# A change to a kernel

A Trainium2 kernel in Tile for eight cores. Each change is traced through the code before it is run; then its result is given, and at the end why.

## The inputs

From the reference program:

~~~python
kernel_name = 'mk_vit_tower_d1_tok_img768_r4_1944f4'
~~~

The reference program's inputs, by name, type and shape, before any split over the cores:

~~~text
x: bfloat16 [32, 3, 96, 96]
L0_tok_ln1_g: bfloat16 [768]
L0_tok_ln1_b: bfloat16 [768]
L0_tok_Wl: bfloat16 [768, 192]
L0_tok_bl: bfloat16 [192]
L0_tok_ln2_g: bfloat16 [192]
L0_tok_ln2_b: bfloat16 [192]
L0_attn_W_qkv: bfloat16 [192, 576]
L0_attn_b_qkv: bfloat16 [576]
L0_attn_W_out: bfloat16 [192, 192]
L0_attn_b_out: bfloat16 [192]
L0_ffn_w_router: bfloat16 [192, 8]
L0_ffn_wi: bfloat16 [8, 192, 768]
L0_ffn_wo: bfloat16 [8, 768, 192]
~~~

## The kernel

This version passes the check below.

~~~python
import ml_dtypes
import numpy as np
from concourse import mybir
from concourse.libnrt import PhysicalAddress, get_dma_mask_from_physical, logical_to_physical_core_id
BF = mybir.dt.bfloat16
F32 = mybir.dt.float32
ACT = mybir.ActivationFunctionType
ALU = mybir.AluOpType
AX = mybir.AxisListType
EPS = 1e-5
NEG = -30000.0
def input_shard_spec():
    return {"x": (("core_a", "core_b", "hbm"), None, None, None)}
class Consts:
    def __init__(self):
        self.cols, self.at, self.n = [], {}, 0
    def add(self, name, a):
        full = np.zeros((128, a.shape[1]), np.float32)
        full[: a.shape[0]] = a
        self.at[name] = (self.n, a.shape[0], a.shape[1])
        self.n += a.shape[1]
        self.cols.append(full)
    def array(self):
        return np.concatenate(self.cols, axis=1)
def make_consts():
    c = Consts()
    c.add("ident", np.eye(128))
    a = np.zeros((100, 36))
    pos = np.zeros((100, 72))
    for i in range(2):
        for q in range(36):
            a[64 * i + q, q + 1 :] = NEG
            pos[64 * i + q, 36 * i + q] = 1
    c.add("aneg", a)
    c.add("aneg3", np.concatenate([np.tile(a, (1, 3)), np.zeros((100, 20))], axis=1))
    c.add("pos", pos)
    sel = np.zeros((24, 8, 128))
    for g in range(8):
        for j in range(3):
            sel[3 * g + j, g, 36 * j : 36 * j + 36] = -1
    c.add("sel", sel.reshape(24, 1024))
    o = np.zeros((108, 2, 128))
    for p in range(108):
        j = p // 36
        for par in range(2):
            o[p, par, 48 * par + 16 * j : 48 * par + 16 * j + 16] = 1
    c.add("oblk", o.reshape(108, 256))
    c.add("tri", np.triu(np.ones((72, 72))))
    c.add("trs", np.triu(np.ones((72, 72)), 1))
    c.add("ones", np.ones((128, 96)))
    c.add("iota", np.tile(np.repeat(np.arange(1, 46), 8), (72, 1)))
    return c
def kernel(tc, ins, outs):
    nc = tc.nc
    out = outs[0]
    C = make_consts()
    cdram = nc.inline_tensor(C.array().astype(ml_dtypes.bfloat16), "cbf")
    km = np.zeros((128, 3), np.float32)
    for p in range(112):
        if p % 64 < 48:
            km[p, (p % 64) // 16] = 1
    fdram = nc.inline_tensor(np.concatenate([np.eye(128, dtype=np.float32), km], axis=1), "cf32")
    V, A, G, T, SP = nc.vector, nc.scalar, nc.gpsimd, nc.tensor, nc.sync
    with (
        tc.sbuf_pool(name="w", bufs=1) as wp,
        tc.psum_pool(name="ps", bufs=1) as pp,
    ):
        nbank = [0]
        def bank(i, shape, dt=F32):
            nbank[0] += 1
            return pp.tile(shape, dt, tag=f"b{i}", name=f"ps{nbank[0]}")
        def sb(shape, dt, name):
            return wp.tile(shape, dt, name=name)
        E = mybir.EngineType
        region = tc.manual_schedule(engines={E.PE, E.Activation, E.DVE, E.Pool})
        region.__enter__()
        xt = sb([112, 24, 96], BF, "xt")
        wg = sb([112, 8, 194], BF, "wg")
        fil = sb([128, 512], BF, "fil")
        selt = sb([16, 80], BF, "selt")
        V.memset(selt[:], 0.0)
        V.memset(fil[:].bitcast(F32), 0.0)
        V.memset(xt[32:64].bitcast(F32), 0.0)
        V.memset(wg[32:64].bitcast(F32), 0.0)
        def warm(b, n, cols=512):
            f = bank(b, [128, 512])
            for _ in range(n):
                T.matmul(f[:, 0:cols], fil[:, 0:128], fil[:, 0:cols], start=True, stop=True)
        x = ins["x"]
        Wl = ins["L0_tok_Wl"]
        wl = sb([48, 16, 192], BF, "wl")
        gb = sb([16, 2, 48], BF, "gb")
        wl_src = Wl[:, :].rearrange("(p k c) e -> c p k e", c=3, k=16)
        xv = x[:, :, :, :].rearrange("b c (hp p1) w -> c p1 b hp w", p1=16)
        def ldx(eng, c, b):
            eng.dma_start(out=xt[16 * c : 16 * c + 16, 6 * b : 6 * b + 6, :], in_=xv[c, :, b])
        def ldw(eng, c):
            eng.dma_start(out=wl[16 * c : 16 * c + 16], in_=wl_src[c])
        A.preload_act_table_set("natural_log_exp_and_others")
        G.dma_start(out=gb[:, 0], in_=ins["L0_tok_ln1_g"][:].rearrange("(p k) -> p k", p=16))
        G.affine_select(
            out=selt[:],
            in_=selt[:],
            compare_op=ALU.not_equal,
            fill=1.0,
            base=32,
            pattern=[[-1, 80]],
            channel_multiplier=1,
        )
        for c in range(3):
            ldw(SP, c)
        ldx(G, 0, 0)
        ldx(G, 1, 0)
        G.dma_start(out=gb[:, 1], in_=ins["L0_tok_ln1_b"][:].rearrange("(p k) -> p k", p=16))
        for c, b in ((2, 0), (2, 1), (0, 1), (2, 2), (0, 2), (0, 3), (2, 3)):
            ldx(SP, c, b)
        for c, b in ((1, 1), (1, 2), (1, 3)):
            ldx(G, c, b)
        bl = sb([1, 192], BF, "bl")
        g2 = sb([72, 192], BF, "g2")
        b2 = sb([72, 192], BF, "b2")
        G.dma_start(out=bl[:], in_=ins["L0_tok_bl"][:].rearrange("(o d) -> o d", o=1))
        cb = sb([128, C.n], BF, "cb")
        wr = sb([96, 2, 8], BF, "wr")
        cf = sb([128, 131], F32, "cf")
        wq = sb([97, 2, 576], BF, "wq")
        wo_ = sb([97, 2, 192], BF, "wout")
        SP.dma_start(out=wr[:], in_=ins["L0_ffn_w_router"][:, :].rearrange("(k p) c -> p k c", k=2))
        SP.dma_start(out=wo_[0:96], in_=ins["L0_attn_W_out"][:, :].rearrange("(k p) c -> p k c", k=2))
        SP.dma_start(out=cb[:], in_=cdram[:, :])
        SP.dma_start(out=wq[0:96], in_=ins["L0_attn_W_qkv"][:, :].rearrange("(k p) c -> p k c", k=2))
        SP.dma_start(out=cf[:], in_=fdram[:, :])
        G.dma_start(out=wo_[96:97, 1, :], in_=ins["L0_attn_b_out"][:].rearrange("(o d) -> o d", o=1))
        G.dma_start(out=g2[:], in_=ins["L0_tok_ln2_g"][:].partition_broadcast(72))
        G.dma_start(out=b2[:], in_=ins["L0_tok_ln2_b"][:].partition_broadcast(72))
        G.dma_start(out=wq[96:97, 1, :], in_=ins["L0_attn_b_qkv"][:].rearrange("(o d) -> o d", o=1))
        wi = sb([96, 8, 2, 768], BF, "wi")
        wo = sb([128, 8, 3, 2, 192], BF, "wo")
        for e in range(0, 8, 2):
            SP.dma_start(
                out=wi[:, e : e + 2].rearrange("p e k f -> p (e k) f"),
                in_=ins["L0_ffn_wi"][e : e + 2, :, :].rearrange("e (k p) f -> p (e k) f", k=2),
            )
        for e in range(0, 8, 2):
            SP.dma_start(
                out=wo[:, e : e + 2].rearrange("p e k s d -> p (e k) (s d)"),
                in_=ins["L0_ffn_wo"][e : e + 2, :, :].rearrange("e (k p s) d -> p (e k) (s d)", k=3, s=2),
            )
        def K(name):
            o, r, n = C.at[name]
            return cb[0:r, o : o + n]
        ident = K("ident")
        aneg, aneg3, pos = K("aneg"), K("aneg3"), K("pos")
        sel = K("sel").rearrange("p (g m) -> p g m", g=8)
        oblk = K("oblk").rearrange("p (a b) -> p a b", a=2)
        tri, trs = K("tri"), K("trs")
        o72 = K("ones")[0:72, 0:72]
        iota = K("iota").rearrange("p (c e) -> p c e", e=8)
        identf = cf[:, 0:128]
        kmask = cf[0:128, 128:131]
        eps = sb([128, 1], F32, "eps")
        V.memset(eps[:], EPS)
        on = sb([112, 96], BF, "on")
        V.memset(on[:], 1.0)
        V.memset(wg[0:48, :, 192:193], 1.0)
        V.memset(wg[64:112, :, 192:193], 1.0)
        xn = sb([72, 2, 224], BF, "xn")
        V.memset(xn[:, :, 192:224], 0.0)
        xnT = sb([97, 2, 144], BF, "xnT")
        aT = sb([97, 2, 144], BF, "aT")
        xz = sb([97, 2, 3, 4, 128], BF, "xz")
        vblk = [sb([108, 2, 2, 2, 128], BF, f"vblk{pr}") for pr in range(2)]
        kb = [sb([128, 4, 128], BF, f"kb{hh}") for hh in range(2)]
        wqk = sb([97, 2, 2, 2, 128], BF, "wqk")
        Gt = sb([72, 2, 8, 64], BF, "Gt")
        eo = sb([128, 4, 192], BF, "eo")
        ht = sb([128, 8, 6, 64], BF, "ht")
        every = sb([72, 7, 2, 192], BF, "every")
        def sm(name, shape, dt=F32):
            return wp.tile(shape, dt, name=name)
        def rstd_of(name, var_ap, shape):
            ln, r = sm(name + "l", shape), sm(name + "r", shape)
            A.activation(ln[:], var_ap, ACT.Ln, bias=eps[0:72])
            A.activation(r[:], ln[:], ACT.Exp, scale=-0.5)
            return r
        warm(7, 5)
        gp = bank(0, [48, 16])
        gq = bank(4, [48, 16])
        gbk = gb[:].rearrange("p g (k c) -> p g k c", c=3)
        def spread(dst, which):
            for c in range(3):
                T.matmul(dst[:], selt[:, 32 - 16 * c : 80 - 16 * c], gbk[:, which, :, c], start=(c == 0), stop=(c == 2))
        gs = sb([48, 16], F32, "gs")
        b1s = sb([48, 16], BF, "b1s")
        spread(gp, 0)
        V.tensor_copy(gs[:], gp[:])
        warm(7, 3)
        spread(gq, 1)
        A.copy(b1s[:], gq[:])
        for k in range(8):
            for s in range(2):
                o = wg[64 * s : 64 * s + 48, k, 0:192]
                i, g = wl[:, 8 * s + k], gs[:, 8 * s + k : 8 * s + k + 1]
                who = "VAVVAVVVAVVAVVAV"[2 * k + s]
                if who == "V":
                    V.tensor_scalar(o, i, g, None, ALU.mult)
                else:
                    A.activation(o, i, ACT.Copy, scale=g)
        Bp, cp_ = bank(1, [72, 192]), bank(3, [72, 192])
        for k in range(16):
            T.matmul(Bp[:], b1s[:, k : k + 1].to_broadcast([48, 72]), wl[:, k], start=(k == 0), stop=False)
        T.matmul(Bp[:], on[0:1, 0:72], bl[:], start=False, stop=True)
        for k in range(8):
            T.matmul(cp_[:], on[:, 0:72], wg[:, k, 0:192], start=(k == 0), stop=(k == 7))
        for hf in range(2):
            V.tensor_copy(xt[64:112, 12 * hf : 12 * hf + 12, 0:88], xt[0:48, 12 * hf : 12 * hf + 12, 8:96])
        xw = xt[:].rearrange("p r (w k) -> p (r w) k", k=16)
        y = [bank(i, [72, 193]) for i in (2, 6)]
        e2 = bank(0, [72, 2])
        Br, cs = sb([72, 192], F32, "Br"), sb([72, 192], F32, "cs")
        A.copy(Br[:], Bp[:])
        xsq, xs2 = [], []
        for t in range(2):
            xsq.append(sb([112, 72, 8], F32, f"xsq{t}"))
            xs2.append(sb([112, 72], BF, f"xs2{t}"))
            A.activation(xsq[t][:], xw[:, t::2, 0:8], ACT.Square)
            if t == 0:
                A.copy(cs[:], cp_[:])
        def y_of(t, ks):
            for k in ks:
                T.matmul(y[t][:], xw[:, t::2, k], wg[:, k, 0:193], start=(k == 0), stop=(k == 7))
        def e2_of(t):
            T.matmul(e2[:, t : t + 1], xs2[t][:], on[:, 0:1], start=True, stop=True)
        def red(t):
            with nc.allow_low_precision("partial sums of squares feed a bf16 matmul"):
                V.tensor_reduce(xs2[t][:], xsq[t][:], AX.X, ALU.add)
        def per_t(name, shape, dt=F32):
            return [sb(shape, dt, f"{name}{t}") for t in range(2)]
        nmu, msq, var = per_t("nmu", [72, 1]), per_t("msq", [72, 1]), per_t("var", [72, 1])
        z, yy, u, h, hc = (per_t(n, [72, 192]) for n in ("z", "yy", "u", "h", "hc"))
        lnt, r1, r2, r3w = per_t("lnt", [72, 3]), per_t("r1", [72, 1]), per_t("r2", [72, 1]), per_t("r3w", [72, 96])
        st2, st3 = per_t("st2", [72, 6]), per_t("st3", [72, 6])
        mv2, mv3 = per_t("mv2", [72, 2]), per_t("mv3", [72, 2])
        def mom(t):
            V.tensor_scalar(nmu[t][:], y[t][:, 192:193], -1.0 / 768, None, ALU.mult)
            V.scalar_tensor_tensor(msq[t][:], y[t][:, 192:193], -1.0 / 768, nmu[t][:], ALU.mult, ALU.mult)
        def var_of(t):
            V.scalar_tensor_tensor(var[t][:], e2[:, t : t + 1], 1.0 / 768, msq[t][:], ALU.mult, ALU.subtract)
            A.activation(lnt[t][:, 0:1], var[t][:], ACT.Ln, bias=eps[0:72])
            A.activation(r1[t][:], lnt[t][:, 0:1], ACT.Exp, scale=-0.5)
        def z_of(t):
            V.scalar_tensor_tensor(z[t][:], cs[:], nmu[t][:], y[t][:, 0:192], ALU.mult, ALU.add)
        def yy_of(t):
            V.scalar_tensor_tensor(yy[t][:], z[t][:], r1[t][:], Br[:], ALU.mult, ALU.add)
        def ln2(t):
            V.bn_stats(st2[t][:], yy[t][:])
            V.bn_aggr(mv2[t][:], st2[t][:])
            A.activation(lnt[t][:, 1:2], mv2[t][:, 1:2], ACT.Ln, bias=eps[0:72])
            A.activation(r2[t][:], lnt[t][:, 1:2], ACT.Exp, scale=-0.5)
        def u_of(t):
            V.scalar_tensor_tensor(u[t][:], yy[t][:], mv2[t][:, 0:1], g2[:], ALU.subtract, ALU.mult)
        def h_of(t):
            V.scalar_tensor_tensor(h[t][:], u[t][:], r2[t][:], b2[:], ALU.mult, ALU.add)
        def ln3(t):
            V.bn_stats(st3[t][:], h[t][:])
            V.bn_aggr(mv3[t][:], st3[t][:])
            A.activation(lnt[t][:, 2:3], mv3[t][:, 1:2], ACT.Ln, bias=eps[0:72])
            A.activation(r3w[t][:], lnt[t][:, 2:3].to_broadcast([72, 96]), ACT.Exp, scale=-0.5)
        def hc_of(t):
            V.tensor_scalar(hc[t][:], h[t][:], mv3[t][:, 0:1], None, ALU.subtract)
        y_of(0, range(8))
        red(0)
        mom(0)
        y_of(1, range(4))
        e2_of(0)
        y_of(1, range(4, 8))
        red(1)
        e2_of(1)
        var_of(0)
        z_of(0)
        mom(1)
        var_of(1)
        wrs = bank(5, [96, 8])
        for kc in range(2):
            T.matmul(wrs[:], on[0:96, :], wr[:, kc], start=(kc == 0), stop=(kc == 1))
        woT = bank(4, [96, 2, 2, 98], BF)
        for dh in range(2):
            for kc in range(2):
                r = 96 + kc
                T.transpose(woT[:, dh, kc, 0:r], wo_[0:r, kc, 96 * dh : 96 * dh + 96], ident[0:r, 0:r])
        warm(7, 9)
        wrc = sb([96, 2, 8], F32, "wrc")
        wrp = sb([96, 2, 2, 8], BF, "wrp")
        woTs = sb([96, 2, 2, 98], BF, "woTs")
        wrss = sb([96, 8], F32, "wrss")
        A.copy(wrss[:], wrs[:])
        A.copy(woTs[:, :, 0, 0:96], woT[:, :, 0, 0:96])
        A.copy(woTs[:, :, 1, 0:97], woT[:, :, 1, 0:97])
        G.memset(xnT[96:97, 1, :], 1.0)
        G.memset(aT[96:97, 1, :], 1.0)
        for hh in range(2):
            G.memset(kb[hh][:].bitcast(F32), 0.0)
        for pr in range(2):
            G.memset(vblk[pr][:].bitcast(F32), 0.0)
        G.memset(wqk[:].bitcast(F32), 0.0)
        for kc in range(2):
            r = 96 + kc
            for qk in range(2):
                src = wq[0:r, kc, 192 * qk : 192 * qk + 192].rearrange("p (h a c) -> p h a c", h=2, a=2)
                dst = wqk[0:r, kc, qk].rearrange("p h (a c) -> p h a c", a=2)[:, :, :, 0:48]
                if qk == 0:
                    G.tensor_scalar(dst, src, 0.25, None, ALU.mult)
                else:
                    G.tensor_copy(dst, src)
        G.tensor_scalar(wrss[:], wrss[:], 1.0 / 192, None, ALU.mult)
        G.tensor_tensor(
            out=wrc[:], in0=wr[:], in1=wrss[:].unsqueeze(1).to_broadcast([96, 2, 8]), op=ALU.subtract
        )
        G.tensor_copy(wrp[:, :, 0], wrc[:])
        G.tensor_tensor(out=wrp[:, :, 1], in0=wrc[:], in1=wrp[:, :, 0], op=ALU.subtract)
        G.memset(xz[:].bitcast(F32), 0.0)
        for j in range(3):
            G.memset(xz[96:97, 1, j, :, 36 * j : 36 * j + 36], 1.0)
        yy_of(0)
        z_of(1)
        ln2(0)
        yy_of(1)
        u_of(0)
        ln2(1)
        h_of(0)
        u_of(1)
        ln3(0)
        wrr = bank(5, [97, 2, 2, 8])
        for kc in range(2):
            r = 96 + kc
            for dh in range(2):
                T.matmul(
                    wrr[0:r, kc], woTs[:, dh, kc, 0:r], wrp[:, dh], start=(dh == 0), stop=(dh == 1)
                )
        wrf = sb([97, 2, 2, 8], F32, "wrf")
        wor = sb([97, 2, 2, 8], BF, "wor")
        S = [bank(1 + par, [100, 2, 2, 3, 36]) for par in range(2)]
        for par in range(2):
            T.matmul(
                S[par][:].rearrange("p h t j k -> p (h t j) k"),
                ident[0:100, 0:100],
                aneg.unsqueeze(1).to_broadcast([100, 12, 36]),
                start=True,
                stop=True,
            )
        htp = [bank((0, 4)[t], [96, 3, 72]) for t in range(2)]
        hT = per_t("hT", [96, 2, 72])
        def to_T(t):
            for kc in range(2):
                T.transpose(htp[t][:, kc], hc[t][:, 96 * kc : 96 * kc + 96], identf[0:72, 0:72])
        def to_xnT(t):
            T.matmul(htp[t][:, 2], r3w[t][:], identf[0:72, 0:72], start=True, stop=True)
            V.tensor_tensor(
                out=xnT[0:96, :, t::2],
                in0=hT[t][:],
                in1=htp[t][:, 2].unsqueeze(1).to_broadcast([96, 2, 72]),
                op=ALU.mult,
            )
        h_of(1)
        hc_of(0)
        to_T(0)
        A.copy(hT[0][:], htp[0][:, 0:2])
        ln3(1)
        to_xnT(0)
        hc_of(1)
        to_T(1)
        A.copy(hT[1][:], htp[1][:, 0:2])
        to_xnT(1)
        A.copy(wrf[0:96, 0], wrr[0:96, 0])
        A.copy(wrf[0:97, 1], wrr[0:97, 1])
        for j in range(3):
            G.tensor_copy(
                xz[0:96, :, j, :, 36 * j : 36 * j + 36],
                xnT[0:96].rearrange("p c (i q) -> p c i q", i=4),
            )
        for kc in range(2):
            r = 96 + kc
            G.tensor_tensor(out=wrf[0:r, kc, 0], in0=wrf[0:r, kc, 0], in1=wrf[0:r, kc, 1], op=ALU.add)
            G.tensor_copy(wor[0:r, kc, 0], wrf[0:r, kc, 0])
            G.tensor_tensor(out=wor[0:r, kc, 1], in0=wrf[0:r, kc, 0], in1=wor[0:r, kc, 0], op=ALU.subtract)
        qs = [sb([128, 144], BF, f"qs{hh}") for hh in range(2)]
        kp, qp = bank(7, [128, 2, 144]), bank(3, [128, 2, 144])
        for hh in range(2):
            for dst, qk in ((kp, 1), (qp, 0)):
                for kc in range(2):
                    r = 96 + kc
                    T.matmul(dst[:, hh], wqk[0:r, kc, qk, hh], xnT[0:r, kc], start=(kc == 0), stop=(kc == 1))
        V.tensor_tensor(
            out=kb[0][:, :, 0:108].rearrange("p i (j k) -> p i j k", j=3),
            in0=kp[:, 0].rearrange("p (i k) -> p i k", i=4).unsqueeze(2).to_broadcast([128, 4, 3, 36]),
            in1=kmask.unsqueeze(1).unsqueeze(3).to_broadcast([128, 4, 3, 36]),
            op=ALU.mult,
        )
        A.copy(qs[0][:], qp[:, 0])
        for j in range(3):
            A.activation(
                kb[1][:, :, 36 * j : 36 * j + 36],
                kp[:, 1].rearrange("p (i k) -> p i k", i=4),
                ACT.Copy,
                scale=kmask[:, j : j + 1],
            )
        V.tensor_copy(qs[1][:], qp[:, 1])
        opr = bank(5, [72, 400])
        op = opr[:, 0:384].rearrange("p (t d) -> p t d", t=2)
        raw = opr[:, 384:400].rearrange("p (t e) -> p t e", t=2)
        T.matmul(op[:, 0], identf[0:72, 0:72], h[0][:], start=True, stop=True)
        mx = sb([100, 2, 2, 2, 3], BF, "mx")
        def s_of(hh):
            for im in range(4):
                for par in range(2):
                    t, i, b = im // 2, im % 2, 64 * par
                    T.matmul(
                        S[par][64 * i : 64 * i + 36, hh, t],
                        qs[hh][b : b + 48, 36 * im : 36 * im + 36],
                        kb[hh][b : b + 48, im, 0:108],
                        start=False,
                        stop=True,
                        skip_group_check=True,
                    )
            for par in range(2):
                V.tensor_reduce(mx[:, par, :, hh], S[par][:, hh], AX.X, ALU.max)
        s_of(0)
        T.matmul(op[:, 1], identf[0:72, 0:72], h[1][:], start=False, stop=True, skip_group_check=True)
        s_of(1)
        st_ = [bank((3, 6)[par], [128, 2, 4, 36]) for par in range(2)]
        for par in range(2):
            T.matmul(
                st_[par][:].rearrange("p h (t i) q -> p (h t) (i q)", t=2),
                aneg3,
                pos.unsqueeze(1).to_broadcast([100, 4, 72]),
                start=True,
                stop=True,
            )
        for hh in range(2):
            for im in range(4):
                for par in range(2):
                    b = 64 * par
                    T.matmul(
                        st_[par][:, hh, im],
                        kb[hh][b : b + 48, im],
                        qs[hh][b : b + 48, 36 * im : 36 * im + 36],
                        start=False,
                        stop=True,
                        skip_group_check=True,
                    )
        vps = [bank((7, 0)[pr], [128, 2, 4, 3, 16]) for pr in range(2)]
        for im in range(4):
            for j in range(3):
                for kc in range(2):
                    r = 96 + kc
                    T.matmul(
                        vps[im // 2][:, im % 2, :, j],
                        xz[0:r, kc, j, im],
                        wq[0:r, kc, 384:576].rearrange("p (g j d) -> p g j d", g=4, j=3)[:, :, j],
                        start=(kc == 0),
                        stop=(kc == 1),
                    )
        for pr in range(2):
            for par in range(2):
                base = vblk[pr][:].rearrange("p i h a c -> p (i h) (a c)")
                A.copy(
                    base[:, :, 176 * par : 176 * par + 48],
                    vps[pr][0:108].rearrange("p i (h a) j d -> p (i h) a (j d)", h=2)[:, :, par],
                )
        mxT = sb([24, 100], BF, "mxT")
        tp = bank(1, [24, 100], BF)
        T.transpose(tp[:], mx[:].rearrange("p a t h j -> p (a t h j)"), ident[0:100, 0:100])
        V.tensor_copy(mxT[:], tp[:])
        for t in range(2):
            for kc in range(2):
                T.matmul(
                    raw[:, t], hT[t][:, kc], wrc[:, kc], start=False, stop=True, skip_group_check=True
                )
        pT = [sb([128, 2, 4, 36], BF, f"pT{par}") for par in range(2)]
        for par in range(2):
            for t in range(2):
                for hh in range(2):
                    for i in range(2):
                        T.matmul(
                            st_[par][:, hh, 2 * t + i],
                            sel[:, 4 * par + 2 * t + hh],
                            mxT[:, 64 * i : 64 * i + 36],
                            start=False,
                            stop=True,
                            skip_group_check=True,
                        )
            A.activation(pT[par][:], st_[par][:], ACT.Exp)
        dn, av = bank(2, [128, 2, 144]), bank(1, [128, 2, 144])
        ld, rd = per_t("ld", [96, 144]), per_t("rd", [96, 144])
        for hh in range(2):
            for par in range(2):
                T.matmul(
                    dn[:, hh],
                    oblk[:, par],
                    pT[par][0:108, hh].rearrange("p i q -> p (i q)"),
                    start=(par == 0),
                    stop=(par == 1),
                )
        V.reciprocal(rd[0][:], dn[0:96, 0])
        A.activation(ld[1][:], dn[0:96, 1], ACT.Ln)
        A.activation(rd[1][:], ld[1][:], ACT.Exp, scale=-1.0)
        for hh in range(2):
            for im in range(4):
                for par in range(2):
                    T.matmul(
                        av[:, hh, 36 * im : 36 * im + 36],
                        vblk[im // 2][:, im % 2, hh, par],
                        pT[par][0:108, hh, im],
                        start=(par == 0),
                        stop=(par == 1),
                    )
        for hh in range(2):
            V.tensor_tensor(out=aT[0:96, hh], in0=av[0:96, hh], in1=rd[hh][:], op=ALU.mult)
        for hh in range(2):
            r = 96 + hh
            for t in range(2):
                for pt in range(2):
                    T.matmul(
                        raw[:, t],
                        aT[0:r, hh, t::2],
                        wor[0:r, hh, pt],
                        start=False,
                        stop=True,
                        skip_group_check=True,
                    )
            for t in range(2):
                T.matmul(
                    op[:, t], aT[0:r, hh, t::2], wo_[0:r, hh], start=False, stop=True, skip_group_check=True
                )
        xn2 = per_t("xn2", [72, 192], BF)
        top = sb([72, 2, 8], F32, "top")
        M = sb([72, 2, 2, 8], BF, "M")
        st4, mv4 = sm("st4", [72, 2, 6]), sm("mv4", [72, 2, 2])
        for t in range(2):
            V.max(top[:, t], raw[:, t])
        V.tensor_tensor(
            out=M[:],
            in0=raw.unsqueeze(2).to_broadcast([72, 2, 2, 8]),
            in1=top[:, :, 0:2].unsqueeze(3).to_broadcast([72, 2, 2, 8]),
            op=ALU.is_equal,
        )
        for t in range(2):
            V.bn_stats(st4[:, t], op[:, t])
        for t in range(2):
            V.bn_aggr(mv4[:, t], st4[:, t])
        r4 = rstd_of("r4", mv4[:, :, 1], [72, 2])
        pb = bank(3, [72, 2, 2, 8])
        T.matmul(
            pb[:].rearrange("p t k e -> p t (k e)"),
            tri,
            M[:, 0].rearrange("p k e -> p (k e)").unsqueeze(1).to_broadcast([72, 2, 16]),
            start=True,
            stop=True,
        )
        T.matmul(pb[:, 0], trs, M[:, 1], start=False, stop=True, skip_group_check=True)
        T.matmul(pb[:, 1], tri, M[:, 1], start=False, stop=True, skip_group_check=True)
        for t in range(2):
            T.matmul(
                pb[:, :, 1],
                o72,
                M[:, t, 0].unsqueeze(1).to_broadcast([72, 2, 8]),
                start=False,
                stop=True,
                skip_group_check=True,
            )
        warm(7, 3)
        D = per_t("D", [72, 45, 8], BF)
        G.memset(Gt[:].bitcast(F32), 0.0)
        G.memset(ht[:].bitcast(F32), 0.0)
        G.memset(every[:].bitcast(F32), 0.0)
        pm = sb([72, 2, 2, 8], F32, "pm")
        pf = sb([72, 2, 8], BF, "pf")
        V.tensor_tensor(out=pm[:], in0=pb[:], in1=M[:], op=ALU.mult)
        V.tensor_tensor(out=pf[:], in0=pm[:, :, 0], in1=pm[:, :, 1], op=ALU.add)
        nb, nm = sm("nb", [72, 2]), sm("nm", [72, 2])
        for t in range(2):
            V.tensor_tensor(
                out=D[t][:],
                in0=iota,
                in1=pf[:, t].unsqueeze(1).to_broadcast([72, 45, 8]),
                op=ALU.is_equal,
            )
        V.scalar_tensor_tensor(nb[:], mv4[:, :, 0], -1.0, r4[:], ALU.mult, ALU.mult)
        A.activation(xn2[1][:], op[:, 1], ACT.Identity, bias=nb[:, 1:2], scale=r4[:, 1:2])
        V.tensor_scalar(xn2[0][:], op[:, 0], mv4[:, 0, 0:1], r4[:, 0:1], ALU.subtract, ALU.mult)
        V.scalar_tensor_tensor(nm[:], top[:, :, 0], -1.0, r4[:], ALU.mult, ALU.mult)
        ein = sb([96, 2, 8, 45], BF, "ein")
        eps_ = [bank((0, 6)[kc], [96, 45, 8]) for kc in range(2)]
        for t in range(2):
            for kc in range(2):
                T.matmul(
                    eps_[kc][:], xn2[t][:, 96 * kc : 96 * kc + 96], D[t][:], start=(t == 0), stop=(t == 1)
                )
        warm(7, 1)
        ex, den = sb([72, 2, 8], F32, "ex"), sm("den", [72, 2])
        for t in range(2):
            A.activation(
                ex[:, t],
                raw[:, t],
                ACT.Exp,
                bias=nm[:, t : t + 1],
                scale=r4[:, t : t + 1],
                accum_out=den[:, t : t + 1],
            )
        for eh in range(2):
            for kc in range(2):
                (V.tensor_copy if kc else A.copy)(
                    ein[:, kc, 4 * eh : 4 * eh + 4],
                    eps_[kc][:].rearrange("p c e -> p e c")[:, 4 * eh : 4 * eh + 4],
                )
        rden = sm("rden", [72, 2])
        V.reciprocal(rden[:], den[:])
        gate = sb([72, 2, 8], BF, "gate")
        V.tensor_tensor(out=gate[:], in0=ex[:], in1=rden[:].unsqueeze(2).to_broadcast([72, 2, 8]), op=ALU.mult)
        for t in range(2):
            G.tensor_tensor(
                out=Gt[:, t, :, 0:45],
                in0=D[t][:].rearrange("p c e -> p e c"),
                in1=gate[:, t].unsqueeze(2).to_broadcast([72, 8, 45]),
                op=ALU.mult,
            )
        cT = sb([128, 4, 2, 72], BF, "cT")
        for e in range(8):
            hp = bank((1, 2, 3, 7)[e % 4], [128, 6, 45])
            for f in range(6):
                kk, s = f // 2, f % 2
                for kc in range(2):
                    T.matmul(
                        hp[:, f],
                        wi[:, e, kc, 256 * kk + s : 256 * kk + 256 : 2],
                        ein[:, kc, e],
                        start=(kc == 0),
                        stop=(kc == 1),
                    )
            if e % 2:
                V.tensor_scalar(ht[:, e, :, 0:45], hp[:], 0.0, None, ALU.max)
            else:
                A.activation(ht[:, e, :, 0:45], hp[:], ACT.Relu)
        cp = bank(0, [128, 4, 2, 72], BF)
        for pr in range(4):
            for t in range(2):
                T.transpose(
                    cp[:, pr, t], Gt[:, t, 2 * pr : 2 * pr + 2].rearrange("p e s -> p (e s)"), ident[0:72, 0:72]
                )
        A.copy(cT[:], cp[:])
        zps = [bank((6, 4, 1, 2)[pr], [128, 192]) for pr in range(4)]
        for pr in range(4):
            for f in range(6):
                kk, s = f // 2, f % 2
                for j in range(2):
                    T.matmul(
                        zps[pr][64 * j : 64 * j + 64],
                        ht[:, 2 * pr + j, f],
                        wo[:, 2 * pr + j, kk, s],
                        start=(f == 0),
                        stop=(f == 5),
                        skip_group_check=True,
                    )
            (A.copy if pr % 2 else V.tensor_copy)(eo[:, pr], zps[pr][:])
        res = sb([72, 2, 192], BF, "res")
        for pr in range(4):
            for t in range(2):
                T.matmul(op[:, t], cT[:, pr, t], eo[:, pr], start=False, stop=True, skip_group_check=True)
        A.copy(res[:], op)
        region.__exit__(None, None, None)
        with tc.collective(replica_groups=[list(range(8))], shared_outs=[every[:]], sems=1) as cc:
            for arm in tc.SwitchCoreId([mybir.EngineType.Pool], n=128):
                rank = arm.logical % 8
                total = 0
                if rank == 0:
                    cc.wait_entry_barrier(synchronizes=[every[:]])
                    for r in range(1, 8):
                        src = logical_to_physical_core_id(arm.logical - rank + r)
                        total += bin(get_dma_mask_from_physical(src, arm.pa.phys)).count("1")
                    cc.wait_inc(cc.sems[0], total, acquire=[every[:]])
                else:
                    dst = PhysicalAddress.from_phys(logical_to_physical_core_id(arm.logical - rank))
                    cc.remote_dma(
                        every[:, rank - 1],
                        res[:],
                        remote_sem=cc.sems[0],
                        pid=dst.pnc,
                        routing_id=dst.rid,
                        dma_engine_mask=get_dma_mask_from_physical(arm.pa.phys, dst.phys),
                    )
        ov = out[:, :, :].rearrange("(r i) n d -> r (i n d)", r=8).rearrange("r (p f) -> p r f", p=72)
        SP.dma_start(out=ov[:, 0], in_=res[:].rearrange("p t d -> p (t d)"))
        SP.dma_start(out=ov[:, 1:8], in_=every[:].rearrange("p r t d -> p r (t d)"))
~~~

## The check

Each version is built for the chip and then run in the instruction-level simulator with its race detector on. The run must end, and the outputs must be finite and agree with the reference within bounds. A version can fail by a data race, a semaphore race, a deadlock, NaN or inf, wrong values, a read of memory that it has not written, or a refusal by the build. The simulator fills memory that was never written with NaN and refuses most reads of bytes that still belong to an earlier tile. Tile gives a tile its slot at its first write; tiles of one tag take their slots in the order in which the code first writes them, while other ready work may be reordered; a deadlock over slots is found when the kernel is built.

## Change 1, to the kernel above

~~~diff
--- before.py
+++ after.py
@@ -164,14 +164,13 @@
         V.memset(on[:], 1.0)
         V.memset(wg[0:48, :, 192:193], 1.0)
         V.memset(wg[64:112, :, 192:193], 1.0)
-        xn = sb([72, 2, 224], BF, "xn")
-        V.memset(xn[:, :, 192:224], 0.0)
         xnT = sb([97, 2, 144], BF, "xnT")
         aT = sb([97, 2, 144], BF, "aT")
         xz = sb([97, 2, 3, 4, 128], BF, "xz")
         vblk = [sb([108, 2, 2, 2, 128], BF, f"vblk{pr}") for pr in range(2)]
         kb = [sb([128, 4, 128], BF, f"kb{hh}") for hh in range(2)]
         wqk = sb([97, 2, 2, 2, 128], BF, "wqk")
+        wkm = sb([97, 2, 512], BF, "wkm")
         Gt = sb([72, 2, 8, 64], BF, "Gt")
         eo = sb([128, 4, 192], BF, "eo")
         ht = sb([128, 8, 6, 64], BF, "ht")
@@ -196,8 +195,9 @@
         V.tensor_copy(gs[:], gp[:])
         warm(7, 3)
         spread(gq, 1)
-        A.copy(b1s[:], gq[:])
         for k in range(8):
+            if k == 4:
+                V.tensor_copy(b1s[:], gq[:])
             for s in range(2):
                 o = wg[64 * s : 64 * s + 48, k, 0:192]
                 i, g = wl[:, 8 * s + k], gs[:, 8 * s + k : 8 * s + k + 1]
@@ -218,14 +218,13 @@
         y = [bank(i, [72, 193]) for i in (2, 6)]
         e2 = bank(0, [72, 2])
         Br, cs = sb([72, 192], F32, "Br"), sb([72, 192], F32, "cs")
-        A.copy(Br[:], Bp[:])
         xsq, xs2 = [], []
         for t in range(2):
             xsq.append(sb([112, 72, 8], F32, f"xsq{t}"))
             xs2.append(sb([112, 72], BF, f"xs2{t}"))
             A.activation(xsq[t][:], xw[:, t::2, 0:8], ACT.Square)
-            if t == 0:
-                A.copy(cs[:], cp_[:])
+        A.copy(cs[:], cp_[:])
+        A.copy(Br[:], Bp[:])
         def y_of(t, ks):
             for k in ks:
                 T.matmul(y[t][:], xw[:, t::2, k], wg[:, k, 0:193], start=(k == 0), stop=(k == 7))
@@ -241,9 +240,13 @@
         lnt, r1, r2, r3w = per_t("lnt", [72, 3]), per_t("r1", [72, 1]), per_t("r2", [72, 1]), per_t("r3w", [72, 96])
         st2, st3 = per_t("st2", [72, 6]), per_t("st3", [72, 6])
         mv2, mv3 = per_t("mv2", [72, 2]), per_t("mv3", [72, 2])
+        def nmu_of(t):
+            V.tensor_scalar(nmu[t][:], y[t][:, 192:193], -1.0 / 768, None, ALU.mult)
+        def msq_of(t):
+            V.scalar_tensor_tensor(msq[t][:], y[t][:, 192:193], -1.0 / 768, nmu[t][:], ALU.mult, ALU.mult)
         def mom(t):
-            V.tensor_scalar(nmu[t][:], y[t][:, 192:193], -1.0 / 768, None, ALU.mult)
-            V.scalar_tensor_tensor(msq[t][:], y[t][:, 192:193], -1.0 / 768, nmu[t][:], ALU.mult, ALU.mult)
+            nmu_of(t)
+            msq_of(t)
         def var_of(t):
             V.scalar_tensor_tensor(var[t][:], e2[:, t : t + 1], 1.0 / 768, msq[t][:], ALU.mult, ALU.subtract)
             A.activation(lnt[t][:, 0:1], var[t][:], ACT.Ln, bias=eps[0:72])
@@ -254,6 +257,7 @@
             V.scalar_tensor_tensor(yy[t][:], z[t][:], r1[t][:], Br[:], ALU.mult, ALU.add)
         def ln2(t):
             V.bn_stats(st2[t][:], yy[t][:])
+        def ln2b(t):
             V.bn_aggr(mv2[t][:], st2[t][:])
             A.activation(lnt[t][:, 1:2], mv2[t][:, 1:2], ACT.Ln, bias=eps[0:72])
             A.activation(r2[t][:], lnt[t][:, 1:2], ACT.Exp, scale=-0.5)
@@ -263,11 +267,12 @@
             V.scalar_tensor_tensor(h[t][:], u[t][:], r2[t][:], b2[:], ALU.mult, ALU.add)
         def ln3(t):
             V.bn_stats(st3[t][:], h[t][:])
+        def ln3b(t):
             V.bn_aggr(mv3[t][:], st3[t][:])
             A.activation(lnt[t][:, 2:3], mv3[t][:, 1:2], ACT.Ln, bias=eps[0:72])
             A.activation(r3w[t][:], lnt[t][:, 2:3].to_broadcast([72, 96]), ACT.Exp, scale=-0.5)
         def hc_of(t):
-            V.tensor_scalar(hc[t][:], h[t][:], mv3[t][:, 0:1], None, ALU.subtract)
+            (V if t else G).tensor_scalar(hc[t][:], h[t][:], mv3[t][:, 0:1], None, ALU.subtract)
         y_of(0, range(8))
         red(0)
         mom(0)
@@ -275,10 +280,13 @@
         e2_of(0)
         y_of(1, range(4, 8))
         red(1)
+        var_of(0)
         e2_of(1)
-        var_of(0)
         z_of(0)
-        mom(1)
+        nmu_of(1)
+        yy_of(0)
+        msq_of(1)
+        z_of(1)
         var_of(1)
         wrs = bank(5, [96, 8])
         for kc in range(2):
@@ -288,7 +296,7 @@
             for kc in range(2):
                 r = 96 + kc
                 T.transpose(woT[:, dh, kc, 0:r], wo_[0:r, kc, 96 * dh : 96 * dh + 96], ident[0:r, 0:r])
-        warm(7, 9)
+        warm(7, 11)
         wrc = sb([96, 2, 8], F32, "wrc")
         wrp = sb([96, 2, 2, 8], BF, "wrp")
         woTs = sb([96, 2, 2, 98], BF, "woTs")
@@ -302,9 +310,17 @@
             G.memset(kb[hh][:].bitcast(F32), 0.0)
         for pr in range(2):
             G.memset(vblk[pr][:].bitcast(F32), 0.0)
+        G.memset(xz[:].bitcast(F32), 0.0)
+        for j in range(3):
+            G.memset(xz[96:97, 1, j, :, 36 * j : 36 * j + 36], 1.0)
         G.memset(wqk[:].bitcast(F32), 0.0)
+        G.memset(wkm[:].bitcast(F32), 0.0)
         for kc in range(2):
             r = 96 + kc
+            src = wq[0:r, kc, 288:384].rearrange("p (a j c) -> p a j c", a=2, j=3)
+            for a in range(2):
+                dst = wkm[0:r, kc, 64 * a : 64 * a + 432].rearrange("p (j x) -> p j x", x=144)[:, :, 0:16]
+                G.tensor_copy(dst, src[:, a])
             for qk in range(2):
                 src = wq[0:r, kc, 192 * qk : 192 * qk + 192].rearrange("p (h a c) -> p h a c", h=2, a=2)
                 dst = wqk[0:r, kc, qk].rearrange("p h (a c) -> p h a c", a=2)[:, :, :, 0:48]
@@ -318,16 +334,13 @@
         )
         G.tensor_copy(wrp[:, :, 0], wrc[:])
         G.tensor_tensor(out=wrp[:, :, 1], in0=wrc[:], in1=wrp[:, :, 0], op=ALU.subtract)
-        G.memset(xz[:].bitcast(F32), 0.0)
-        for j in range(3):
-            G.memset(xz[96:97, 1, j, :, 36 * j : 36 * j + 36], 1.0)
-        yy_of(0)
-        z_of(1)
         ln2(0)
+        ln2b(0)
         yy_of(1)
         u_of(0)
         ln2(1)
         h_of(0)
+        ln2b(1)
         u_of(1)
         ln3(0)
         wrr = bank(5, [97, 2, 2, 8])
@@ -355,22 +368,31 @@
                 T.transpose(htp[t][:, kc], hc[t][:, 96 * kc : 96 * kc + 96], identf[0:72, 0:72])
         def to_xnT(t):
             T.matmul(htp[t][:, 2], r3w[t][:], identf[0:72, 0:72], start=True, stop=True)
+            A.copy(r3b[t][:], htp[t][:, 2])
             V.tensor_tensor(
                 out=xnT[0:96, :, t::2],
-                in0=hT[t][:],
-                in1=htp[t][:, 2].unsqueeze(1).to_broadcast([96, 2, 72]),
+                in0=htp[t][:, 0:2],
+                in1=r3b[t][:].unsqueeze(1).to_broadcast([96, 2, 72]),
                 op=ALU.mult,
             )
+        r3b = per_t("r3b", [96, 72])
+        warm(7, 4)
         h_of(1)
+        ln3b(0)
         hc_of(0)
+        ln3(1)
+        ln3b(1)
+        hc_of(1)
+        opr = bank(5, [72, 384])
+        op = opr[:].rearrange("p (t d) -> p t d", t=2)
+        T.matmul(op[:, 0], identf[0:72, 0:72], h[0][:], start=True, stop=True)
         to_T(0)
+        to_T(1)
+        to_xnT(0)
         A.copy(hT[0][:], htp[0][:, 0:2])
-        ln3(1)
-        to_xnT(0)
-        hc_of(1)
-        to_T(1)
+        to_xnT(1)
         A.copy(hT[1][:], htp[1][:, 0:2])
-        to_xnT(1)
+        warm(7, 1)
         A.copy(wrf[0:96, 0], wrr[0:96, 0])
         A.copy(wrf[0:97, 1], wrr[0:97, 1])
         for j in range(3):
@@ -384,31 +406,32 @@
             G.tensor_copy(wor[0:r, kc, 0], wrf[0:r, kc, 0])
             G.tensor_tensor(out=wor[0:r, kc, 1], in0=wrf[0:r, kc, 0], in1=wor[0:r, kc, 0], op=ALU.subtract)
         qs = [sb([128, 144], BF, f"qs{hh}") for hh in range(2)]
-        kp, qp = bank(7, [128, 2, 144]), bank(3, [128, 2, 144])
-        for hh in range(2):
-            for dst, qk in ((kp, 1), (qp, 0)):
-                for kc in range(2):
-                    r = 96 + kc
-                    T.matmul(dst[:, hh], wqk[0:r, kc, qk, hh], xnT[0:r, kc], start=(kc == 0), stop=(kc == 1))
+        kp, kq = bank(7, [128, 144]), bank(6, [128, 3, 144])
+        qp = bank(3, [128, 2, 144])
+        xnr = [xnT[0 : 96 + kc, kc] for kc in range(2)]
+        def proj(dst, w):
+            for kc in range(2):
+                T.matmul(dst, w(kc, 96 + kc), xnr[kc], start=(kc == 0), stop=(kc == 1))
+        proj(kp[:], lambda kc, r: wqk[0:r, kc, 1, 0])
         V.tensor_tensor(
             out=kb[0][:, :, 0:108].rearrange("p i (j k) -> p i j k", j=3),
-            in0=kp[:, 0].rearrange("p (i k) -> p i k", i=4).unsqueeze(2).to_broadcast([128, 4, 3, 36]),
+            in0=kp[:].rearrange("p (i k) -> p i k", i=4).unsqueeze(2).to_broadcast([128, 4, 3, 36]),
             in1=kmask.unsqueeze(1).unsqueeze(3).to_broadcast([128, 4, 3, 36]),
             op=ALU.mult,
         )
+        proj(qp[:, 0], lambda kc, r: wqk[0:r, kc, 0, 0])
         A.copy(qs[0][:], qp[:, 0])
         for j in range(3):
-            A.activation(
-                kb[1][:, :, 36 * j : 36 * j + 36],
-                kp[:, 1].rearrange("p (i k) -> p i k", i=4),
-                ACT.Copy,
-                scale=kmask[:, j : j + 1],
-            )
+            proj(kq[:, j], lambda kc, r: wkm[0:r, kc, 128 * j : 128 * j + 128])
+        A.copy(
+            kb[1][:, :, 0:108].rearrange("p i (j k) -> p i j k", j=3),
+            kq[:].rearrange("p j (i k) -> p i j k", i=4),
+        )
+        proj(qp[:, 1], lambda kc, r: wqk[0:r, kc, 0, 1])
         V.tensor_copy(qs[1][:], qp[:, 1])
-        opr = bank(5, [72, 400])
-        op = opr[:, 0:384].rearrange("p (t d) -> p t d", t=2)
-        raw = opr[:, 384:400].rearrange("p (t e) -> p t e", t=2)
-        T.matmul(op[:, 0], identf[0:72, 0:72], h[0][:], start=True, stop=True)
+        T.matmul(op[:, 1], identf[0:72, 0:72], h[1][:], start=False, stop=True, skip_group_check=True)
+        raw = bank(4, [72, 2, 8])
+        T.matmul(raw[:], fil[0:72, 0:72], fil[0:72, 0:16], start=True, stop=True)
         mx = sb([100, 2, 2, 2, 3], BF, "mx")
         def s_of(hh):
             for im in range(4):
@@ -425,7 +448,6 @@
             for par in range(2):
                 V.tensor_reduce(mx[:, par, :, hh], S[par][:, hh], AX.X, ALU.max)
         s_of(0)
-        T.matmul(op[:, 1], identf[0:72, 0:72], h[1][:], start=False, stop=True, skip_group_check=True)
         s_of(1)
         st_ = [bank((3, 6)[par], [128, 2, 4, 36]) for par in range(2)]
         for par in range(2):
@@ -449,7 +471,7 @@
                         skip_group_check=True,
                     )
         vps = [bank((7, 0)[pr], [128, 2, 4, 3, 16]) for pr in range(2)]
-        for im in range(4):
+        def v_of(im):
             for j in range(3):
                 for kc in range(2):
                     r = 96 + kc
@@ -460,26 +482,25 @@
                         start=(kc == 0),
                         stop=(kc == 1),
                     )
-        for pr in range(2):
+        def v_out(pr, eng):
             for par in range(2):
                 base = vblk[pr][:].rearrange("p i h a c -> p (i h) (a c)")
-                A.copy(
+                eng(
                     base[:, :, 176 * par : 176 * par + 48],
                     vps[pr][0:108].rearrange("p i (h a) j d -> p (i h) a (j d)", h=2)[:, :, par],
                 )
+        v_of(0)
+        v_of(1)
+        v_out(0, A.copy)
         mxT = sb([24, 100], BF, "mxT")
         tp = bank(1, [24, 100], BF)
         T.transpose(tp[:], mx[:].rearrange("p a t h j -> p (a t h j)"), ident[0:100, 0:100])
         V.tensor_copy(mxT[:], tp[:])
-        for t in range(2):
-            for kc in range(2):
-                T.matmul(
-                    raw[:, t], hT[t][:, kc], wrc[:, kc], start=False, stop=True, skip_group_check=True
-                )
+        v_of(2)
         pT = [sb([128, 2, 4, 36], BF, f"pT{par}") for par in range(2)]
-        for par in range(2):
-            for t in range(2):
-                for hh in range(2):
+        for hh in range(2):
+            for par in range(2):
+                for t in range(2):
                     for i in range(2):
                         T.matmul(
                             st_[par][:, hh, 2 * t + i],
@@ -489,7 +510,9 @@
                             stop=True,
                             skip_group_check=True,
                         )
-            A.activation(pT[par][:], st_[par][:], ACT.Exp)
+                A.activation(pT[par][:, hh], st_[par][:, hh], ACT.Exp)
+        v_of(3)
+        v_out(1, V.tensor_copy)
         dn, av = bank(2, [128, 2, 144]), bank(1, [128, 2, 144])
         ld, rd = per_t("ld", [96, 144]), per_t("rd", [96, 144])
         for hh in range(2):
@@ -501,9 +524,9 @@
                     start=(par == 0),
                     stop=(par == 1),
                 )
-        V.reciprocal(rd[0][:], dn[0:96, 0])
-        A.activation(ld[1][:], dn[0:96, 1], ACT.Ln)
-        A.activation(rd[1][:], ld[1][:], ACT.Exp, scale=-1.0)
+            A.activation(ld[hh][:], dn[0:96, hh], ACT.Ln)
+        for hh in range(2):
+            A.activation(rd[hh][:], ld[hh][:], ACT.Exp, scale=-1.0)
         for hh in range(2):
             for im in range(4):
                 for par in range(2):
@@ -514,9 +537,14 @@
                         start=(par == 0),
                         stop=(par == 1),
                     )
-        for hh in range(2):
             V.tensor_tensor(out=aT[0:96, hh], in0=av[0:96, hh], in1=rd[hh][:], op=ALU.mult)
-        for hh in range(2):
+        for t in range(2):
+            for kc in range(2):
+                T.matmul(
+                    raw[:, t], hT[t][:, kc], wrc[:, kc], start=False, stop=True, skip_group_check=True
+                )
+        warm(7, 2)
+        def logit(hh):
             r = 96 + hh
             for t in range(2):
                 for pt in range(2):
@@ -528,10 +556,17 @@
                         stop=True,
                         skip_group_check=True,
                     )
+        def oproj(hh):
+            r = 96 + hh
             for t in range(2):
                 T.matmul(
                     op[:, t], aT[0:r, hh, t::2], wo_[0:r, hh], start=False, stop=True, skip_group_check=True
                 )
+        logit(0)
+        oproj(0)
+        logit(1)
+        oproj(1)
+        warm(7, 1)
         xn2 = per_t("xn2", [72, 192], BF)
         top = sb([72, 2, 8], F32, "top")
         M = sb([72, 2, 2, 8], BF, "M")
@@ -540,7 +575,7 @@
             V.max(top[:, t], raw[:, t])
         V.tensor_tensor(
             out=M[:],
-            in0=raw.unsqueeze(2).to_broadcast([72, 2, 2, 8]),
+            in0=raw[:].unsqueeze(2).to_broadcast([72, 2, 2, 8]),
             in1=top[:, :, 0:2].unsqueeze(3).to_broadcast([72, 2, 2, 8]),
             op=ALU.is_equal,
         )
@@ -568,7 +603,7 @@
                 stop=True,
                 skip_group_check=True,
             )
-        warm(7, 3)
+        warm(7, 5)
         D = per_t("D", [72, 45, 8], BF)
         G.memset(Gt[:].bitcast(F32), 0.0)
         G.memset(ht[:].bitcast(F32), 0.0)
~~~

### Trace

1. Inventory, in diff order.
- `xn` and its memset go; `wkm` [97, 2, 512] bf16 is added.
- The `b1s` copy from `gq` (bank 4) moves to Vector at k == 4.
- The `Br` and `cs` copies (banks 1, 3) move behind both `Square` activations.
- `mom`, `ln2`, `ln3` are split; `hc_of(0)` moves to Pool; `var_of(0)`, `yy_of(0)`, `z_of(1)` move earlier.
- Warm counts change (bank 7).
- The `xz` memsets move up; Pool fills `wkm`.
- `to_xnT` gains `r3b`; `opr` (bank 5) shrinks to 384 columns, and its first write moves ahead of `to_T(0)`.
- `kp` becomes [128, 144] in bank 7, `kq` takes bank 6, `qp` stays in bank 3.
- `raw` gets bank 4 and a zero matmul.
- `v_of`, `v_out`, the exp per head, the reciprocal through Ln/Exp, and the order of logits and output projection change.

2. Dropped and new names. After the diff only `xn2` and `xnT` remain as similar names, and neither is `xn`. `r3b` is created before the first call of `to_xnT`, so the closure finds it. SBUF change: `xn` used 896 bytes per partition, `wkm` uses 2048, `r3b` 2 × 288; the growth is below 2 KiB.

3. `b1s`. `spread(gq, 1)` writes `gq` before the loop. At k == 4 Vector copies it; `T.matmul(Bp[:], b1s...` comes after the loop. The next bank 4 tile, `woT`, is first written later than that copy. Bank 4 is orderly here.

4. Layer-norm moves. `var_of(0)` reads `e2[:, 0:1]` before `e2_of(1)` writes column 1 with `start=True`. Does that flag damage column 0? The Trainium skill's page on PSUM states that it clears bits and not data, and column 0 is already read anyway. `yy_of(0)` needs `z[0]`, `r1[0]` and `Br`; all have writers printed above it. `msq_of(1)` follows `nmu_of(1)`, and `var_of(1)` follows both. `ln2b` and `ln3b` each come after their `bn_stats`.

5. `wkm` indices. Source: `wq[0:r, kc, 288:384]`, 96 columns, as a = 2, j = 3, c = 16. Destination for a = 0: columns 0:432, blocks at 0, 144, 288. For a = 1: 64:496, blocks at 64, 208, 352. In block j of 128 columns these are offsets 16j and 64 + 16j, which is exactly where `kmask[p, j]` is 1. Last end: 352 + 16 = 368, below 512. The remaining columns come from the memset. The projection `wkm[0:r, kc, 128 * j : 128 * j + 128]` therefore gives the masked head 1 keys. `kq` takes 3 × 144 × 4 = 1728 bytes, within a 2048-byte bank.

6. Operand legality. `to_xnT` now takes `htp` from PSUM and `r3b` from SBUF, one PSUM tensor, which Vector allows. `hc_of(0)` on Pool reads `h` and `mv3`, both in SBUF. The `wkm` copies on Pool are SBUF to SBUF.

7. Bank 5, in code order. Tiles: `wrs`, then `wrr = bank(5, [97, 2, 2, 8])`, then `opr = bank(5, [72, 384])`. All carry tag `b5` in a pool with `bufs=1`. `wrr` is written by four matmuls. Its readers are
`A.copy(wrf[0:96, 0], wrr[0:96, 0])` and `A.copy(wrf[0:97, 1], wrr[0:97, 1])`.
Before the change both stood ahead of the first `opr` matmul. Now `T.matmul(op[:, 0], identf[0:72, 0:72], h[0][:], start=True, stop=True)` stands ahead of `to_T(0)`, and the two copies still stand after `warm(7, 1)`.

8. Can the `opr` write obtain its slot? It needs the release of `wrr`, and a release depends on all accessors, the two Scalar copies included. So TensorE holds at `op[:, 0]` until those copies are done.

9. Can the copies run while TensorE is held? On Scalar the code order after `ln3b(1)` is: `A.copy(r3b[0][:], htp[0][:, 2])`, `A.copy(hT[0]...)`, `A.copy(r3b[1]...)`, `A.copy(hT[1]...)`, then the `wrf` copies. The first reads column 2 of `htp[0]`, written by `T.matmul(htp[t][:, 2], r3w[t][:], ...)`. That matmul follows `op[:, 0]` on TensorE.
The cycle is: `op[:, 0]` waits for the `wrf` copies; these wait behind `r3b[0]` on Scalar; `r3b[0]` waits for the `htp[0]` matmul; that waits behind `op[:, 0]` on TensorE.

10. Could reordering break the cycle? The data alone would let the `wrf` copies run earlier, since they need only `wrr`. The whole region is inside `tc.manual_schedule(engines={E.PE, E.Activation, E.DVE, E.Pool})`, which lists both engines; by its name it leaves their order to the code. The builder's code for it is not printed. With that order kept, the cycle is certain.

11. Other bank turnovers.
- Bank 4: `htp[1]` is last read by the `hT[1]` copy, before `raw`.
- Bank 6: `y[1]` is finished by `z_of(1)`; `kq` is copied before `st_[1]`.
- Bank 3: `qp` is copied twice before `st_[0]`.
- Bank 7: `kp` is read before `vps[0]`, and `v_out(0)` precedes `warm(7, 2)`.
- Bank 0: `htp[0]` is read before `v_of(2)`; `v_out(1)` precedes `eps_`.
- Banks 1 and 2: the `S` reductions precede `tp` and `dn`.
Only bank 5 is taken over before its previous tile's last read.

12. Accumulation. `raw[:]` starts with zeros from `fil` across 16 columns, setting the bits; later matmuls add. `op[:, 1]` has `start=False` after `op[:, 0]` cleared the bank's bits, so its first write overwrites and later ones add. The separate banks remove any mixing.

13. `v_of(0)` and `v_of(1)` fill `vps[0]` before `v_out(0)`; 2 and 3 fill `vps[1]` before `v_out(1)`. `pT[par][:, hh]` is written for both heads before the `dn` matmuls. `rd[hh]` is the exp of minus the Ln of `dn`, written before the `aT` products.

14. Weighing. The arithmetic and operands trace clean. The single fault is the `opr` slot, requested on TensorE while `wrr` still has readers queued on Scalar behind work that TensorE itself must produce. The forecast is a slot deadlock found at build; the remaining doubt is whether the unseen scheduler may lift the `wrf` copies.

Verdict before the run: it deadlocks (chance of passing: 10 in 100).

### Result

The version deadlocked.

~~~text
concourse.bass_interp.DeadlockException: Deadlock detected!
Tile ps19_421 (needed by I-422, InstMatmult from kernel.py::388) is waiting for a slot of tag 'b5' of pool 'ps' (bufs=1); all of that tag's slots are held by ps13_389.
If the tiles on a line above must be live at the same time, raise bufs= for their tag or give some of them another tag.
Core 0, ins I-423, InstMatmult from kernel.py::368 deadlocked waiting for instruction I-422, InstMatmult from kernel.py::388 to start in instruction I-423
Core 0, ins I-424, InstMatmult from kernel.py::368 deadlocked waiting for instruction I-423, InstMatmult from kernel.py::368 to start in instruction I-424
Core 0, ins I-425, InstMatmult from kernel.py::368 deadlocked waiting for instruction I-424, InstMatmult from kernel.py::368 to start in instruction I-425
Core 0, ins I-427, InstMatmult from kernel.py::370 deadlocked waiting for instruction I-424, InstMatmult from kernel.py::368 to start in instruction I-427
Core 0, ins I-427, InstMatmult from kernel.py::370 deadlocked waiting for instruction I-426, InstMatmult from kernel.py::368 to start in instruction I-427
Core 0, ins I-428, InstTensorCopy from kernel.py::371 deadlocked waiting for instruction I-427, InstMatmult from kernel.py::370 to complete in instruction I-428
Core 0, ins I-428, InstTensorCopy from kernel.py::371 deadlocked waiting for instruction I-424, InstMatmult from kernel.py::368 to complete in instruction I-428
Core 0, ins I-428, InstTensorCopy from kernel.py::371 deadlocked waiting for instruction I-423, InstMatmult from concourse/ker
~~~

## Trying a fix

Steps 7 to 9 already found this fault. Counting `bank` calls makes ps13_389 `wrr` and ps19_421 `opr`. I-422 is `op[:, 0]`; I-427 is `htp[0]` column 2, and I-428 the first `r3b` copy. The message is cut there. The `wrf` copies must precede `opr`.

~~~diff
--- before.py
+++ after.py
@@ -384,4 +384,6 @@
         ln3b(1)
         hc_of(1)
+        A.copy(wrf[0:96, 0], wrr[0:96, 0])
+        A.copy(wrf[0:97, 1], wrr[0:97, 1])
         opr = bank(5, [72, 384])
         op = opr[:].rearrange("p (t d) -> p t d", t=2)
@@ -394,6 +396,4 @@
         A.copy(hT[1][:], htp[1][:, 0:2])
         warm(7, 1)
-        A.copy(wrf[0:96, 0], wrr[0:96, 0])
-        A.copy(wrf[0:97, 1], wrr[0:97, 1])
         for j in range(3):
             G.tensor_copy(
~~~

Both readers of `wrr` now stand on Scalar ahead of the `r3b` copies. They need only the `wrr` matmuls, which TensorE meets before `op[:, 0]` and whose operands come from earlier Scalar and Pool work. The slot is then released without a cycle. No tile or count is added. The other bank turnovers trace in order; what remains is a race or a numeric difference that the deadlock hid, which weighs little. Chance of passing: 88 in 100.

The patched version passed the check.

The patched version passed the check, so the order of the two `wrf` copies on Scalar was the fault; it was not run on a chip. The patch cures it: `wrr` has had its last reads before `opr` asks for the slot. It gives up the place of those copies behind the `r3b` and `hT` copies, which now queue after them. Giving `wrr` another bank, whose next tile is first written after those copies, may be another place to mend. The two hunks were tested only together.

## Why change 1 failed

The pool has `bufs=1`, so `opr` can take the slot of `b5` only after every accessor of `wrr`. That is the rule step 8 uses, and both the deadlock and the repair agree with it. In the passing kernel both `wrf` copies preceded the first `opr` matmul, which protected the slot. No program results from the build that deadlocked, so there is nothing of it to run on a chip.

The trace in hindsight. Step 2's list of similar names leaves out `xnr`, which the diff adds; nothing rests on that, since `xnr` only slices `xnT`. Steps 7 to 9 decided the case, and they hold. Step 10 left open whether the unseen ordering code could lift the `wrf` copies and rested on the name `tc.manual_schedule`; the result settles that they were not lifted. Step 11's reading that only bank 5 is taken over too early is borne out by the patched version, which moves nothing but the two `wrf` copies and passed. The finding of no other fault in steps 2 to 6, 12 and 13 agrees with that pass in the simulator.

To carry over. When a hand-ordered kernel moves the first write of a tile earlier, or a last access of the tile before it later, list the last accesses of the previous tile of that `bufs=1` tag, and check that none is queued behind work which the waiting engine itself must still issue.
